# A change to a kernel

A Trainium2 kernel in Tile. Each change is traced through the code before it is run; then its result is given, and at the end why.

## The inputs

From the reference program:

~~~python
kernel_name = 'mk_xattn_ffn_d1_seqx_r4_ed9e60'
~~~

The reference program's inputs, by name, type and shape:

~~~text
x: float32 [2, 1024, 256]
ctx_1024: float32 [2, 154, 256]
L0_xattn_Wq: float32 [16, 256, 16]
L0_xattn_bq: float32 [16, 16]
L0_xattn_Wk: float32 [16, 256, 16]
L0_xattn_bk: float32 [16, 16]
L0_xattn_Wv: float32 [16, 256, 16]
L0_xattn_bv: float32 [16, 16]
L0_xattn_Wo: float32 [256, 256]
L0_xattn_bo: float32 [256]
L0_ffn_router_w: float32 [8, 256]
L0_ffn_w1: float32 [8, 1024, 256]
L0_ffn_w2: float32 [8, 256, 1024]
~~~

## The kernel

This version passes the check below.

~~~python
from contextlib import ExitStack
import concourse.bass as bass
import concourse.tile as tile
from concourse import mybir
from concourse._compat import with_exitstack
from concourse.masks import make_identity
F32 = mybir.dt.float32
AF = mybir.ActivationFunctionType
ALU = mybir.AluOpType
AX = mybir.AxisListType
PSUM = bass.MemoryType.PSUM
P = 128
B, S, D = 2, 1024, 256
H, DK = 16, 16
SC = 154
KC = SC // 2
E, FF, TOPK = 8, 1024, 2
EPS = 1e-5
NT = B * S // P
TB = 4
NB = NT // TB
DC = D // P
HC = FF // P
HPC = P // DK
NR = B * S
RPT = NR // P
LAST = E * RPT
NJ = TOPK * NR // P + E - 1
FULL = {n: TOPK * n * TB - E + 1 for n in (2, 3, 4)}
NOBODY = 1 << 20
I32 = mybir.dt.int32
QJ = 4
QG = H // QJ
QR = P // QJ
SM = P
SX = SC - P
@with_exitstack
def kernel_body(
    ctx: ExitStack,
    tc: tile.TileContext,
    x: bass.AP,
    cx: bass.AP,
    wq: bass.AP,
    wk: bass.AP,
    wv: bass.AP,
    wo: bass.AP,
    bq: bass.AP,
    bk: bass.AP,
    bv: bass.AP,
    bo: bass.AP,
    rw: bass.AP,
    w1: bass.AP,
    w2: bass.AP,
    out: bass.AP,
):
    nc = tc.nc
    const = ctx.enter_context(tc.tile_pool(name="const", bufs=1))
    work = ctx.enter_context(tc.tile_pool(name="work", bufs=2))
    ps = ctx.enter_context(tc.tile_pool(name="ps", bufs=2, space=PSUM))
    def ps_two(name):
        return ps.tile([P, 2, 512], F32, tag="two", name=name, bufs=2)
    def ps_one(shape, name):
        return ps.tile(shape, F32, tag="one", name=name, bufs=3)
    def ps_y(shape, name):
        return ps.tile(shape, F32, tag="y", name=name, bufs=1)
    def temp(shape, name):
        return work.tile(shape, F32, tag="et", name=name, bufs=4)
    cx_sb = temp([P, B, D], "cx_sb")
    cxr_sb = temp([SX, B, D], "cxr_sb")
    rows = cx.rearrange("(b s) d -> s b d", b=B)
    nc.sync.dma_start(out=cx_sb, in_=rows[0:SM])
    nc.sync.dma_start(out=cxr_sb, in_=rows[SM:SC])
    x_sb = []
    for n in range(NB):
        t = const.tile([P, TB, D], F32, name=f"x_sb{n}")
        x_sb.append(t)
    def load_x(n):
        rows = x[n * TB * P : (n + 1) * TB * P, :]
        nc.sync.dma_start(out=x_sb[n], in_=rows.rearrange("(i p) d -> p i d", p=P))
    def load(ap, shape, name):
        t = const.tile(shape, F32, name=name)
        nc.sync.dma_start(out=t, in_=ap)
        return t
    wk_sb = temp([P, DC, D], "wk_sb")
    nc.sync.dma_start(out=wk_sb, in_=wk)
    load_x(0)
    bkp = const.tile([P, QG], F32, name="bkp")
    bqp = const.tile([P, QG], F32, name="bqp")
    nc.vector.memset(bkp, 0.0)
    nc.vector.memset(bqp, 0.0)
    for src, dst in ((bk, bkp), (bq, bqp)):
        for j in range(QJ):
            for half in range(QG // DC):
                r = (half * QJ + j) * DK
                nc.sync.dma_start(
                    out=dst[j * QR : j * QR + DK, half : QG : QG // DC], in_=src[r : r + DK, :]
                )
    wv_sb = work.tile([P, DC, D], F32, tag="er", name="wv_sb", bufs=1)
    nc.sync.dma_start(out=wv_sb, in_=wv)
    wq_sb = temp([P, DC, D], "wq_sb")
    nc.sync.dma_start(out=wq_sb, in_=wq)
    bv_sb = load(bv.partition_broadcast(P), [P, D], "bv_sb")
    for n in range(1, NB):
        load_x(n)
    wop = const.tile([P, DC, D], F32, name="wop")
    for j in range(QJ):
        for gg in range(2):
            r = (gg * QJ + j) * DK
            nc.sync.dma_start(
                out=wop[j * QR + gg * DK : j * QR + (gg + 1) * DK, :, :], in_=wo[r : r + DK, :, :]
            )
    bo_sb = load(bo.partition_broadcast(P), [P, D], "bo_sb")
    rw_sb = load(rw, [P, DC, E], "rw_sb")
    ident = const.tile([P, P], F32, name="ident")
    make_identity(nc, ident)
    below = const.tile([P, P], F32, name="below")
    nc.gpsimd.memset(below, 1.0)
    nc.gpsimd.affine_select(
        out=below, in_=below, compare_op=ALU.is_gt, fill=0.0, base=0,
        pattern=[[1, P]], channel_multiplier=-1,
    )
    ones = const.tile([P, P], F32, name="ones")
    nc.gpsimd.memset(ones, 1.0)
    tok = const.tile([P, NT], I32, name="tok")
    nc.gpsimd.iota(tok, pattern=[[P, NT]], base=0, channel_multiplier=1)
    first = const.tile([P, E], F32, name="first")
    nc.gpsimd.iota(
        first, pattern=[[NR, E]], base=0, channel_multiplier=0,
        allow_small_or_imprecise_dtypes=True,
    )
    before = const.tile([P, E, E], F32, name="before")
    nc.gpsimd.memset(before, 1.0)
    nc.gpsimd.affine_select(
        out=before, in_=before, compare_op=ALU.is_gt, fill=0.0, base=0,
        pattern=[[1, E], [-1, E]], channel_multiplier=0,
    )
    upto = const.tile([P, E, E], F32, name="upto")
    nc.gpsimd.memset(upto, 1.0)
    nc.gpsimd.affine_select(
        out=upto, in_=upto, compare_op=ALU.is_ge, fill=0.0, base=0,
        pattern=[[1, E], [-1, E]], channel_multiplier=0,
    )
    many = const.tile([1, 2, RPT], F32, name="many")
    for k, base in enumerate((1, P)):
        nc.gpsimd.iota(
            many[:, k, :], pattern=[[P, RPT]], base=base, channel_multiplier=0,
            allow_small_or_imprecise_dtypes=True,
        )
    jth = const.tile([1, NJ], F32, name="jth")
    nc.gpsimd.iota(
        jth, pattern=[[1, NJ]], base=0, channel_multiplier=0,
        allow_small_or_imprecise_dtypes=True,
    )
    eps_sb = const.tile([P, 1], F32, name="eps_sb")
    nc.gpsimd.memset(eps_sb, EPS)
    dram = ctx.enter_context(tc.tile_pool(name="dram", bufs=1, space=bass.MemoryType.DRAM))
    x2n_d = dram.tile([NR, D], F32, name="x2n_d")
    tab_d = dram.tile([(LAST + 1) * P, 2], F32, name="tab_d")
    nobody = work.tile([P, LAST + 1, 2], F32, tag="hT", name="nobody")
    nc.gpsimd.memset(nobody, 0.0)
    nc.gpsimd.memset(nobody.bitcast(I32)[:, :, 0:1], NOBODY)
    nc.sync.dma_start(out=tab_d.rearrange("(p a) c -> p a c", p=P), in_=nobody)
    w2_sb = const.tile([P, E, HC * D], F32, name="w2_sb")
    def load_w2(e):
        nc.sync.dma_start(out=w2_sb[:, e, :], in_=w2[e].rearrange("p h d -> p (h d)"))
    def moments(mv, i, src):
        st = work.tile([P, nc.vector.BN_STATS_DIM], F32, tag="st", name="st", bufs=4)
        nc.vector.bn_stats(out=st, in_=src)
        nc.vector.bn_aggr(out=mv[:, i, :], in_=st)
    def inverse_deviation(mv, n, name):
        sd = work.tile([P, n], F32, tag=f"sd{name}", name=f"sd{name}")
        nc.scalar.activation(sd, mv[:, :, 1], AF.Sqrt, bias=eps_sb)
        r = work.tile([P, n], F32, tag=f"rs{name}", name=f"rs{name}")
        nc.vector.reciprocal(r, sd)
        return r
    def normalized(eng, src, mv, r, i):
        xn = work.tile([P, D], F32, tag="xn", name="xn", bufs=4)
        eng.tensor_scalar(
            xn, src, mv[:, i, 0:1], r[:, i : i + 1], ALU.subtract, ALU.mult
        )
        return xn
    mv1 = const.tile([P, NT, 2], F32, name="mv1")
    def first_norm(n):
        for i in range(TB):
            moments(mv1, n * TB + i, x_sb[n][:, i, :])
        return inverse_deviation(mv1[:, n * TB : (n + 1) * TB, :], TB, f"a{n}")
    wqp = const.tile([P, DC, QG, QJ, QR], F32, name="wqp")
    wkp = work.tile([P, DC, QG, QJ, QR], F32, tag="hT", name="wkp")
    for eng, src, dst in ((nc.vector, wk_sb, wkp), (nc.gpsimd, wq_sb, wqp)):
        eng.memset(dst, 0.0)
        for dc in range(DC):
            eng.tensor_copy(
                dst[:, dc, :, :, 0:DK],
                src[:, dc, :].rearrange("p (g j k) -> p g j k", g=QG, j=QJ),
            )
    mark = const.tile([P, 1], F32, name="mark")
    nc.vector.tensor_reduce(out=mark, in_=ident[:, DK::QR], axis=AX.X, op=ALU.add)
    nc.vector.tensor_scalar(bkp, bkp, mark, None, ALU.add)
    nc.vector.tensor_scalar(bqp, bqp, DK**-0.5, None, ALU.mult)
    cxT = work.tile([P, DC, B, SC], F32, tag="u", name="cxT", bufs=1)
    for dc in range(DC):
        tp = ps_one([P, B, SC], f"tpc{dc}")
        for b in range(B):
            cols = slice(dc * P, (dc + 1) * P)
            nc.tensor.transpose(tp[:, b, 0:SM], cx_sb[:, b, cols], ident)
            nc.tensor.transpose(tp[:, b, SM:SC], cxr_sb[:, b, cols], ident[:SX, :SX])
        nc.vector.tensor_copy(cxT[:, dc], tp)
    kaug = const.tile([P, B, QG, SC], F32, name="kaug")
    for g in range(QG):
        kp = ps_one([P, B, SC], f"kp{g}")
        for dc in range(DC):
            nc.tensor.matmul(
                kp, wkp[:, dc, g].rearrange("p j k -> p (j k)"), cxT[:, dc],
                start=dc == 0, stop=dc == DC - 1,
            )
        nc.scalar.activation(kaug[:, :, g, :], kp, AF.Identity, bias=bkp[:, g : g + 1])
    krem = const.tile([P, B, QG, QJ, QR], F32, name="krem")
    nc.gpsimd.memset(krem, 0.0)
    for j in range(QJ):
        r = slice(j * QR, (j + 1) * QR)
        for b in range(B):
            nc.gpsimd.tensor_copy(krem[r, b, :, j, 0:SX], kaug[r, b, :, SM:SC])
    vaug = const.tile([P, B, QG, QJ, QR], F32, name="vaug")
    nc.gpsimd.memset(vaug, 1.0)
    vrem = const.tile([P, B, QG, QJ, QR], F32, name="vrem")
    nc.gpsimd.memset(vrem, 0.0)
    cxrT = work.tile([P, DC, B, QJ, QR], F32, tag="w", name="cxrT", bufs=1)
    nc.gpsimd.memset(cxrT, 0.0)
    for b in range(B):
        for dc in range(DC):
            nc.vector.tensor_copy(
                cxrT[:, dc, b, :, 0:SX],
                cxT[:, dc, b, SM:SC].unsqueeze(1).to_broadcast([P, QJ, SX]),
            )
    bv_v = bv_sb.rearrange("p (g j k) -> p g j k", g=QG, j=QJ)
    for b in range(B):
        vp = ps_one([P, D], f"vp{b}")
        for dc in range(DC):
            nc.tensor.matmul(
                vp, cxT[:, dc, b, 0:SM], wv_sb[:, dc, :], start=dc == 0, stop=dc == DC - 1
            )
        nc.vector.tensor_tensor(
            vaug[:, b, :, :, 0:DK], vp.rearrange("p (g j k) -> p g j k", g=QG, j=QJ), bv_v,
            ALU.add,
        )
        vr = ps_one([P, D], f"vr{b}")
        for dc in range(DC):
            nc.tensor.matmul(
                vr, cxrT[:, dc, b].rearrange("p j k -> p (j k)"), wv_sb[:, dc, :],
                start=dc == 0, stop=dc == DC - 1,
            )
        vr_v = vr.rearrange("p (g j k) -> p g j k", g=QG, j=QJ)
        for j in range(QJ):
            r = slice(j * QR, j * QR + SX)
            nc.vector.tensor_tensor(
                vrem[r, b, :, j, 0:DK], vr_v[r, :, j, :], bv_v[r, :, j, :], ALU.add
            )
            nc.vector.memset(vrem[r, b, :, j, DK:QR], 1.0)
    rs1 = [first_norm(n) for n in range(NB)]
    state: dict = {}
    def prep_norm(n):
        state["xn", n] = [
            normalized(nc.gpsimd, x_sb[n][:, i, :], mv1[:, n * TB : (n + 1) * TB, :], rs1[n], i)
            for i in range(TB)
        ]
    def flip_half(n, key, to, dc):
        if dc == 0:
            state[to, n] = work.tile([P, DC, TB * P], F32, tag="xT", name=f"{to}{n}", bufs=1)
        dst = state[to, n]
        tp = ps_one([P, TB * P], f"{to}{n}_{dc}")
        for i, src in enumerate(state[key, n]):
            nc.tensor.transpose(
                tp[:, i * P : (i + 1) * P], src[:, dc * P : (dc + 1) * P], ident
            )
        if dc % 2:
            nc.scalar.copy(dst[:, dc, :], tp)
        else:
            nc.vector.tensor_copy(dst[:, dc, :], tp)
    negmax = const.tile([P, TB, QG, QJ, QR], F32, name="negmax")
    nc.gpsimd.memset(negmax, 0.0)
    def prep_q(n, g):
        if g == 0:
            state["q", n] = work.tile([P, QG, TB * P], F32, tag="q", name=f"q{n}")
        xnT = state["xnT", n]
        qp = ps_one([P, TB * P], f"qp{n}_{g}")
        for dc in range(DC):
            nc.tensor.matmul(
                qp, wqp[:, dc, g].rearrange("p j k -> p (j k)"), xnT[:, dc, :],
                start=dc == 0, stop=dc == DC - 1,
            )
        nc.scalar.activation(
            state["q", n][:, g, :], qp, AF.Identity, bias=bqp[:, g : g + 1], scale=DK**-0.5
        )
    def maxima(n, i, half):
        b, q = n * TB * P // S, state["q", n]
        g0 = half * 2
        sc = [ps_two(f"mx{n}_{i}_{half}_{pair}") for pair in range(2)]
        for gg in range(2):
            for j in range(QJ):
                r = slice(j * QR, j * QR + DK)
                nc.tensor.matmul(
                    sc[j // 2][:, j % 2, gg * SC : (gg + 1) * SC],
                    q[r, g0 + gg, i * P : (i + 1) * P], kaug[r, b, g0 + gg, :],
                    start=True, stop=True,
                )
        for pair in range(2):
            nc.vector.tensor_reduce(
                out=negmax[:, i, g0 : g0 + 2, pair * 2 : pair * 2 + 2, DK].rearrange(
                    "p g j -> p j g"
                ),
                in_=sc[pair][:, :, 0 : 2 * SC].rearrange("p j (g s) -> p j g s", g=2),
                axis=AX.X, op=ALU.max, negate=True,
            )
    def lower(n, g):
        q = state["q", n]
        tp = ps_one([P, TB * P], f"nm{n}_{g}")
        for i in range(TB):
            nc.tensor.transpose(
                tp[:, i * P : (i + 1) * P],
                negmax[:, i, g].rearrange("p j k -> p (j k)"), ident,
            )
        nc.vector.tensor_tensor(q[:, g, :], q[:, g, :], tp, ALU.add)
    def exps(n, g):
        b, q = n * TB * P // S, state["q", n]
        st = [ps_two(f"st{n}_{g}_{pair}") for pair in range(2)]
        for j in range(QJ):
            r = slice(j * QR, j * QR + DK + 1)
            nc.tensor.matmul(
                st[j // 2][:, j % 2, :], kaug[r, b, g, 0:SM], q[r, g, :], start=True, stop=True
            )
        for pair in range(2):
            et = temp([P, 2, TB * P], f"et{n}_{g}_{pair}")
            nc.scalar.activation(et, st[pair], AF.Exp)
            state["et", n, g, pair] = et
    def last_exps(n, half):
        b, q = n * TB * P // S, state["q", n]
        st = ps_two(f"sr{n}_{half}")
        for gg in range(2):
            g = half * 2 + gg
            nc.tensor.matmul(
                st[:, gg, :], krem[:, b, g].rearrange("p j k -> p (j k)"), q[:, g, :],
                start=True, stop=True,
            )
        et = work.tile([P, 2, TB * P], F32, tag="er", name=f"er{n}_{half}", bufs=1)
        nc.scalar.activation(et, st, AF.Exp)
        state["er", n, half] = et
    def values(n, g):
        b, half, gg = n * TB * P // S, g // 2, g % 2
        if g == 0:
            state["catT", n] = work.tile([P, DC, TB * P], F32, tag="catT", name=f"catT{n}", bufs=1)
        if gg == 0:
            state["u", n, half] = work.tile([P, 2, TB * P], F32, tag="u", name=f"u{n}_{half}", bufs=1)
        u = state["u", n, half]
        av = ps_one([P, TB * P], f"av{n}_{g}")
        nc.tensor.matmul(
            av, vrem[:, b, g].rearrange("p j k -> p (j k)"), state["er", n, half][:, gg, :],
            start=True, stop=False,
        )
        for j in range(QJ):
            nc.tensor.matmul(
                av[j * QR : (j + 1) * QR, :], vaug[:, b, g, j, :],
                state["et", n, g, j // 2][:, j % 2, :], start=False, stop=True,
            )
        nc.vector.transpose(u[:, gg, :], av)
        if gg:
            uv = u.rearrange("p g (b r) -> p b g r", r=QR)
            rd = work.tile([P, TB * P // QR, 2], F32, tag="rd", name=f"rd{n}_{half}")
            nc.vector.reciprocal(rd, uv[:, :, :, DK])
            w = work.tile([P, TB * P], F32, tag="w", name=f"w{n}_{half}", bufs=1)
            shape = [P, TB * P // QR, 2, DK]
            nc.vector.tensor_tensor(
                w.rearrange("p (b g k) -> p b g k", g=2, k=DK), uv[:, :, :, 0:DK],
                rd.unsqueeze(3).to_broadcast(shape), ALU.mult,
            )
            nc.vector.transpose(state["catT", n][:, half, :], w)
    mv2 = const.tile([P, NT, 2], F32, name="mv2")
    def add_bias(n):
        nc.gpsimd.tensor_tensor(
            x_sb[n], x_sb[n], bo_sb.unsqueeze(1).to_broadcast([P, TB, D]), ALU.add
        )
    def project(n, half):
        catT = state["catT", n]
        op = ps_one([P, 2, D], f"op{n}_{half}")
        for ii in range(2):
            i = half * 2 + ii
            for c in range(DC):
                nc.tensor.matmul(
                    op[:, ii, :], catT[:, c, i * P : (i + 1) * P], wop[:, c, :],
                    start=c == 0, stop=c == DC - 1,
                )
        two = slice(half * 2, half * 2 + 2)
        nc.vector.tensor_tensor(x_sb[n][:, two, :], op, x_sb[n][:, two, :], ALU.add)
        for i in (half * 2, half * 2 + 1):
            t = n * TB + i
            acc = x_sb[n][:, i, :]
            nc.sync.dma_start(out=out[t * P : (t + 1) * P, :], in_=acc)
            moments(mv2, t, acc)
            state["acc", t] = acc
    def second_norm(n):
        mv = mv2[:, n * TB : (n + 1) * TB, :]
        r = inverse_deviation(mv, TB, "b")
        state["x2n", n] = [
            normalized(nc.vector, state.pop(("acc", n * TB + i)), mv, r, i) for i in range(TB)
        ]
    def keep_rows(n):
        for i in range(TB):
            t = n * TB + i
            nc.sync.dma_start(out=x2n_d[t * P : (t + 1) * P, :], in_=state["x2n", n][i])
    seen = const.tile([P, E], F32, name="seen")
    nc.gpsimd.memset(seen, 0.0)
    def logits(n):
        x2T = state.pop(("x2T", n))
        lp = ps_one([P, TB, E], f"lp{n}")
        for i in range(TB):
            for dc in range(DC):
                nc.tensor.matmul(
                    lp[:, i, :], x2T[:, dc, i * P : (i + 1) * P], rw_sb[:, dc, :],
                    start=dc == 0, stop=dc == DC - 1,
                )
        shape = [P, TB, E]
        full = [P, TB, E, E]
        def small(s, name, dt=F32):
            return work.tile(s, dt, tag=name, name=f"{name}{n}", bufs=1)
        mx = small([P, TB], "mx")
        nc.vector.tensor_reduce(out=mx, in_=lp, axis=AX.X, op=ALU.max)
        pr = small(shape, "pr")
        nc.vector.tensor_tensor(pr, lp, mx.unsqueeze(2).to_broadcast(shape), ALU.subtract)
        nc.scalar.activation(pr, pr, AF.Exp)
        sm = small([P, TB], "sm")
        nc.vector.tensor_reduce(out=sm, in_=pr, axis=AX.X, op=ALU.add)
        nc.vector.reciprocal(sm, sm)
        nc.vector.tensor_tensor(pr, pr, sm.unsqueeze(2).to_broadcast(shape), ALU.mult)
        pj = pr.unsqueeze(2).to_broadcast(full)
        pe = pr.unsqueeze(3).to_broadcast(full)
        gt = work.tile(full, F32, tag="xn", name=f"gt{n}", bufs=4)
        nc.vector.tensor_tensor(gt, pj, pe, ALU.is_gt)
        eq = work.tile(full, F32, tag="xn", name=f"eq{n}", bufs=4)
        nc.vector.tensor_tensor(eq, pj, pe, ALU.is_equal)
        nc.vector.tensor_tensor(eq, eq, before.unsqueeze(1).to_broadcast(full), ALU.mult)
        nc.vector.tensor_tensor(gt, gt, eq, ALU.add)
        rank = small(shape, "rank")
        nc.vector.tensor_reduce(out=rank, in_=gt, axis=AX.X, op=ALU.add)
        took = small(shape, "took")
        nc.vector.tensor_scalar(took, rank, float(TOPK), None, ALU.is_lt)
        base = small(shape, "base")
        for i in range(TB):
            nc.vector.tensor_copy(base[:, i, :], seen)
            nc.vector.tensor_tensor(seen, seen, took[:, i, :], ALU.add)
        state["routed", n] = pr, rank, took, base
    def place(n):
        pr, rank, took, base = state.pop(("routed", n))
        shape = [P, TB, E]
        def small(s, name, dt=F32):
            return work.tile(s, dt, tag=name, name=f"{name}{n}", bufs=1)
        pp = ps_one([P, TB, E], f"pp{n}")
        nc.tensor.matmul(pp, below, took, start=True, stop=False)
        nc.tensor.matmul(pp, ones, base, start=False, stop=True)
        row = small(shape, "row")
        nc.vector.tensor_tensor(row, pp, first.unsqueeze(1).to_broadcast(shape), ALU.add)
        rows = small([P, TB, TOPK], "rows")
        entry = work.tile([P, TB, TOPK, 2], F32, tag="entry", name=f"entry{n}")
        for k in range(TOPK):
            one = small(shape, f"one{k}")
            nc.vector.tensor_scalar(one, rank, float(k), None, ALU.is_equal)
            pick = small(shape, f"pick{k}")
            nc.vector.tensor_tensor(pick, one, row, ALU.mult)
            nc.vector.tensor_reduce(out=rows[:, :, k], in_=pick, axis=AX.X, op=ALU.add)
            nc.vector.tensor_tensor(pick, one, pr, ALU.mult)
            nc.vector.tensor_reduce(out=entry[:, :, k, 1], in_=pick, axis=AX.X, op=ALU.add)
            nc.vector.tensor_copy(
                entry.bitcast(I32)[:, :, k, 0], tok[:, n * TB : (n + 1) * TB]
            )
        rows_i = work.tile([P, TB, TOPK], I32, tag="rows_i", name=f"rows_i{n}")
        nc.vector.tensor_copy(rows_i, rows)
        for i in range(TB):
            for k in range(TOPK):
                ins = nc.gpsimd.indirect_dma_start(
                    out=tab_d,
                    out_offset=bass.IndirectOffsetOnAxis(ap=rows_i[:, i, k : k + 1], axis=0),
                    in_=entry[:, i, k, :],
                    in_offset=None,
                )
                tc.declare_no_dep(ins.ins, group="table", reason="distinct rows")
                tc.add_to_no_dep_group("table", ins.ins)
    done = const.tile([1, E + 1], F32, name="done")
    nc.gpsimd.memset(done, 0.0)
    def plan(first_j, count, full):
        np_ = ps_one([P, E], f"np{first_j}")
        nc.tensor.matmul(np_, ones, seen, start=True, stop=True)
        def small(s, name, dt=F32):
            return work.tile(s, dt, tag=name, name=f"{name}{first_j}", bufs=1)
        num = small([1, E], "num")
        nc.vector.tensor_copy(num, np_[0:1, :])
        cmp = small([1, E, RPT], "cmp")
        nc.vector.tensor_tensor(
            cmp, num.unsqueeze(2).to_broadcast([1, E, RPT]),
            many[:, int(full)].unsqueeze(1).to_broadcast([1, E, RPT]), ALU.is_ge,
        )
        til = small([1, E], "til")
        nc.vector.tensor_reduce(out=til, in_=cmp, axis=AX.X, op=ALU.add)
        nc.vector.tensor_tensor(til, til, done[:, 0:E], ALU.subtract)
        part = small([1, E, E], "part")
        nc.vector.tensor_tensor(
            part, til.unsqueeze(1).to_broadcast([1, E, E]), upto[0:1], ALU.mult
        )
        end = small([1, E], "end")
        nc.vector.tensor_reduce(out=end, in_=part, axis=AX.X, op=ALU.add)
        over = work.tile([1, NJ, E], F32, tag="over", name=f"over{first_j}", bufs=1)[:, 0:count, :]
        nc.vector.tensor_tensor(
            over, jth[:, 0:count].unsqueeze(2).to_broadcast([1, count, E]),
            end.unsqueeze(1).to_broadcast([1, count, E]), ALU.is_ge,
        )
        which = const.tile([1, 2, count], F32, name=f"which{first_j}")
        nc.vector.tensor_reduce(out=which[:, 0, :], in_=over, axis=AX.X, op=ALU.add)
        nc.vector.tensor_scalar(which[:, 0, :], which[:, 0, :], float(E - 1), None, ALU.min)
        skip = small([1, E], "skip")
        nc.vector.tensor_scalar(skip, til, -1.0, float(RPT), ALU.mult, ALU.add)
        nc.vector.tensor_tensor(skip, skip, done[:, 0:E], ALU.subtract)
        nc.vector.tensor_tensor(skip, skip, done[:, 1 : E + 1], ALU.add)
        nc.vector.tensor_tensor(
            over, over, skip.unsqueeze(1).to_broadcast([1, count, E]), ALU.mult
        )
        nc.vector.tensor_reduce(out=which[:, 1, :], in_=over, axis=AX.X, op=ALU.add)
        nc.vector.scalar_tensor_tensor(
            out=which[:, 1, :], in0=jth[:, 0:count], scalar=done[:, 0:1], in1=which[:, 1, :],
            op0=ALU.add, op1=ALU.add,
        )
        nc.vector.tensor_scalar(which[:, 1, :], which[:, 1, :], float(LAST), None, ALU.min)
        which_i = const.tile([1, 2, count], I32, name=f"which_i{first_j}")
        nc.vector.tensor_copy(which_i, which)
        for k in range(count):
            state["which", first_j + k] = which_i[:, :, k : k + 1]
        if full:
            nc.vector.tensor_tensor(end, end, til, ALU.subtract)
            nc.vector.tensor_scalar(end, end, -1.0, float(count), ALU.mult, ALU.add)
            nc.vector.tensor_scalar(end, end, 0.0, None, ALU.max)
            nc.vector.tensor_tensor(end, end, til, ALU.min)
            nc.vector.tensor_tensor(done[:, 0:E], done[:, 0:E], end, ALU.add)
    SP, PE = mybir.EngineType.SP, mybir.EngineType.PE
    xg = [const.tile([P, D], F32, name=f"xg{i}") for i in range(3)]
    ag = [const.tile([P, D], F32, name=f"ag{i}") for i in range(3)]
    for t in xg + ag:
        nc.gpsimd.memset(t, 0.0)
    ents = const.tile([P, NJ, 2], F32, name="ents")
    def chosen(j, row, engine, most):
        return nc.values_load(
            state["which", j][0:1, row, :], engines=[engine], min_val=0, max_val=most,
            skip_runtime_bounds_check_because="clamped by plan()",
        )
    def entries(j):
        tile_ = chosen(j, 1, SP, LAST)
        nc.sync.dma_start(out=ents[:, j, :], in_=tab_d[bass.ds(tile_ * P, P), :])
    def row_of(j):
        return bass.IndirectOffsetOnAxis(ap=ents.bitcast(I32)[:, j, 0:1], axis=0)
    def reach(j):
        return next((n * TB * P for n, count in sorted(FULL.items()) if j < count), NR)
    def fetch_weights(j):
        e = chosen(j, 0, SP, E - 1)
        w1t = work.tile([P, DC, FF], F32, tag="w1", name=f"w1_{j}")
        nc.sync.dma_start(out=w1t, in_=w1[bass.ds(e, 1)].rearrange("e p c f -> p (e c) f"))
        state["w1", j] = w1t
    def fetch_rows(j):
        nc.gpsimd.indirect_dma_start(
            out=xg[j % 3], out_offset=None, in_=x2n_d[0 : reach(j), :], in_offset=row_of(j),
            bounds_check=reach(j) - 1, oob_is_err=False,
        )
    def flip_rows(j):
        xgT = work.tile([P, DC, P], F32, tag="xgT", name=f"xgT{j}")
        tp = ps_one([P, DC, P], f"xgt{j}")
        for dc in range(DC):
            nc.tensor.transpose(tp[:, dc, :], xg[j % 3][:, dc * P : (dc + 1) * P], ident)
        nc.vector.tensor_copy(xgT, tp)
        state["xgT", j] = xgT
    def expand(j, half):
        if half == 0:
            state["hT", j] = work.tile([P, HC, P], F32, tag="hT", name=f"hT{j}")
        w1t, xgT, hT = state["w1", j], state["xgT", j], state["hT", j]
        hp = ps_one([P, HC // 2, P], f"hp{j}_{half}")
        for q in range(HC // 2):
            hc = half * (HC // 2) + q
            for dc in range(DC):
                nc.tensor.matmul(
                    hp[:, q, :], w1t[:, dc, hc * P : (hc + 1) * P], xgT[:, dc, :],
                    start=dc == 0, stop=dc == DC - 1,
                )
        nc.scalar.activation(hT[:, half * (HC // 2) : (half + 1) * (HC // 2), :], hp, AF.Gelu)
    def gather_sum(j):
        if j < FULL[NB]:
            return
        nc.gpsimd.indirect_dma_start(
            out=ag[j % 3], out_offset=None, in_=out[0 : reach(j), :], in_offset=row_of(j),
            bounds_check=reach(j) - 1, oob_is_err=False,
        )
    def contract(j, half):
        hT = state["hT", j]
        if half == 0:
            state["e", j] = chosen(j, 0, PE, E - 1)
            state["yp", j] = ps_y([P, D], f"yp{j}")
        e, yp = state["e", j], state["yp", j]
        flat = w2_sb.rearrange("p e f -> p (e f)")
        for hc in range(half * (HC // 2), (half + 1) * (HC // 2)):
            nc.tensor.matmul(
                yp, hT[:, hc, :], flat[:, bass.ds(e * (HC * D) + hc * D, D)],
                start=hc == 0, stop=hc == HC - 1,
            )
        if half == 0:
            return
        if j < FULL[NB]:
            nc.vector.tensor_scalar(ag[j % 3], yp, ents[:, j, 1:2], None, ALU.mult)
            nc.gpsimd.indirect_dma_start(
                out=out[0 : reach(j), :], in_=ag[j % 3], in_offset=None, out_offset=row_of(j),
                bounds_check=reach(j) - 1, compute_op=ALU.add,
            )
            return
        nc.vector.scalar_tensor_tensor(
            out=ag[j % 3], in0=yp, scalar=ents[:, j, 1:2], in1=ag[j % 3],
            op0=ALU.mult, op1=ALU.add,
        )
        nc.gpsimd.indirect_dma_start(
            out=out[0 : reach(j), :], in_=ag[j % 3], in_offset=None, out_offset=row_of(j),
            bounds_check=reach(j) - 1, oob_is_err=False,
        )
    def run(steps):
        for what, *args in steps:
            what(*args)
    def flips(n, key, to):
        return [(flip_half, n, key, to, dc) for dc in range(DC)]
    def middle(n):
        p, m = n - 1, n + 1
        old, new, newer = n > 0, m < NB, m + 1 < NB
        q = [(prep_q, m, g) for g in range(QG)] if new and n else [None] * QG
        mx = [(maxima, m, i, half) for i in range(TB) for half in range(2)] if new else [None] * 8
        x2 = flips(p, "x2n", "x2T") if old else [None] * DC
        xt = flips(m + 1, "xn", "xnT") if newer else [None] * DC
        steps = [
            (exps, n, 0), old and (values, p, QG - 1), (last_exps, n, 0), q[0],
            old and (project, p, 0), (exps, n, 1), old and (project, p, 1), q[1],
            old and (second_norm, p), q[2], mx[0], q[3], (values, n, 0), mx[1],
            old and (keep_rows, p), x2[0], (load_w2, n * 2), (exps, n, 2), x2[1], mx[2],
            old and (logits, p), newer and (prep_norm, m + 1), mx[3], (values, n, 1),
            (last_exps, n, 1), (add_bias, n), mx[4], old and (place, p), xt[0], mx[5], xt[1],
        ]
        if p in (1, 2):
            j0 = FULL.get(p, 0)
            steps += tiles_from(j0, FULL[p + 1] - j0)
        steps += [
            (load_w2, n * 2 + 1), mx[6], (exps, n, 3), mx[7], (values, n, 2),
        ] + ([(lower, m, g) for g in range(QG)] if new else [])
        return [step for step in steps if step]
    def tiles_from(j0, count):
        first = [(fetch_weights, 0), (entries, 0), (fetch_weights, 1)] if j0 == 0 else []
        rest = [(entries, j) for j in range(j0 + (j0 == 0), j0 + count)]
        return [(plan, j0, count, True)] + first + rest
    def last():
        n = NB - 1
        return [
            (values, n, QG - 1), (project, n, 0), (project, n, 1), (second_norm, n), (keep_rows, n),
        ] + flips(n, "x2n", "x2T") + [(logits, n), (place, n)]
    def experts(j0, j1, listed=()):
        def fetch(k):
            if k >= j1:
                return []
            early = [(fetch_weights, k)] if ("w1", k) not in state else []
            return early + ([] if k in listed else [(entries, k)]) + [(fetch_rows, k)]
        for j in range(j0, j1):
            first, final = j == j0, j == j1 - 1
            if first:
                yield fetch(j) + fetch(j + 1) + [(flip_rows, j)]
            yield fetch(j + 2) + [(expand, j, 0)]
            yield ([] if final else [(flip_rows, j + 1)]) + [(expand, j, 1)]
            if first:
                yield [(gather_sum, j)]
            else:
                yield [(contract, j - 1, 0)]
                yield [(contract, j - 1, 1), (gather_sum, j)]
        yield [(contract, j1 - 1, 0), (contract, j1 - 1, 1)]
    def both(steps, parts, every):
        k = 0.0
        for step in steps:
            run([step])
            k += every
            while k >= 1:
                k -= 1
                run(next(parts, []))
    with tc.manual_schedule(engines={mybir.EngineType.PE}):
        run([(prep_norm, 0)] + flips(0, "xn", "xnT") + [(prep_q, 0, g) for g in range(QG)])
        run([(prep_norm, 1), (maxima, 0, 0, 0)])
        also = flips(1, "xn", "xnT") + [(prep_q, 1, g) for g in range(QG)]
        for k in range(1, TB * 2):
            run(also[k - 1 : k] + [(maxima, 0, k // 2, k % 2)])
        run([(lower, 0, g) for g in range(QG)])
        for n in range(2):
            run(middle(n))
        n1, n2, n3 = FULL[2], FULL[3], FULL[4]
        parts = experts(0, NJ, range(n2))
        steps = middle(2)
        known = max(k for k, step in enumerate(steps) if step[0] is entries) + 1
        run(steps[:known])
        both(steps[known:], parts, 1.2)
        both(middle(3), parts, 0.8)
        both(last(), parts, 2.0)
        plan(n2, n3 - n2, True)
        for _ in range(4):
            run(next(parts))
        plan(n3, NJ - n3, False)
        for part in parts:
            run(part)
def _rows(np, a):
    return a.reshape(-1, P, a.shape[-1]).transpose(1, 0, 2)
def _laid_out(np, x, ctx_1024, Wq, bq, Wk, bk, Wv, bv, Wo, bo, router_w, w1, w2):
    def heads(w):
        return _rows(np, w.transpose(1, 0, 2).reshape(D, H * DK))
    return {
        "x": x.reshape(B * S, D),
        "cx": ctx_1024.reshape(B * SC, D),
        "wq": heads(Wq),
        "wk": heads(Wk),
        "wv": heads(Wv),
        "wo": _rows(np, Wo),
        "bq": bq.reshape(DC, P).T,
        "bk": bk.reshape(DC, P).T,
        "bv": bv.reshape(1, D),
        "bo": bo.reshape(1, D),
        "rw": _rows(np, router_w.T),
        "w1": w1.reshape(E, FF, DC, P).transpose(0, 3, 2, 1),
        "w2": w2.reshape(E, D, HC, P).transpose(0, 3, 2, 1),
    }
_INS = [
    "x", "ctx_1024", "L0_xattn_Wq", "L0_xattn_bq", "L0_xattn_Wk", "L0_xattn_bk",
    "L0_xattn_Wv", "L0_xattn_bv", "L0_xattn_Wo", "L0_xattn_bo", "L0_ffn_router_w",
    "L0_ffn_w1", "L0_ffn_w2",
]
_ORDER = ["x", "cx", "wq", "wk", "wv", "wo", "bq", "bk", "bv", "bo", "rw", "w1", "w2"]
def kernel(**inputs):
    import numpy as _np
    import concourse.bacc as _bacc
    import concourse.tile as _tile
    from concourse import mybir as _mybir
    from concourse.bass_utils import run_bass_kernel_spmd as _run
    nc = _bacc.Bacc("TRN2", target_bir_lowering=False, num_devices=1)
    laid = _laid_out(_np, *[_np.asarray(inputs[name]) for name in _INS])
    arrays, args = {}, []
    for name in _ORDER:
        a = _np.ascontiguousarray(laid[name])
        arrays[f"in_{name}_dram"] = a
        args.append(nc.dram_tensor(f"in_{name}_dram", a.shape, _mybir.dt.from_np(a.dtype), kind="ExternalInput").ap())
    args.append(nc.dram_tensor("out_0_dram", (B * S, D), _mybir.dt.float32, kind="ExternalOutput").ap())
    with _tile.TileContext(nc) as tc:
        kernel_body(tc, *args)
    r = _run(nc, [arrays], core_ids=[0])
    return r.results[0]["out_0_dram"].reshape(B, S, D)
~~~

## The check

Each version is built for the chip and then run in the instruction-level simulator with its race detector on. The run must end, and the outputs must be finite and agree with the reference within bounds. A version can fail by a data race, a semaphore race, a deadlock, NaN or inf, wrong values, a read of memory that it has not written, or a refusal by the build. The simulator fills memory that was never written with NaN and refuses most reads of bytes that still belong to an earlier tile. Tile gives a tile its slot at its first write; tiles of one tag take their slots in the order in which the code first writes them, while other ready work may be reordered; a deadlock over slots is found when the kernel is built.

## Change 1, to the kernel above

~~~diff
--- before.py
+++ after.py
@@ -27,6 +27,7 @@
 LAST = E * RPT
 NJ = TOPK * NR // P + E - 1
 FULL = {n: TOPK * n * TB - E + 1 for n in (2, 3, 4)}
+FREE = FULL[2]
 NOBODY = 1 << 20
 I32 = mybir.dt.int32
 QJ = 4
@@ -167,9 +168,11 @@
         st = work.tile([P, nc.vector.BN_STATS_DIM], F32, tag="st", name="st", bufs=4)
         nc.vector.bn_stats(out=st, in_=src)
         nc.vector.bn_aggr(out=mv[:, i, :], in_=st)
-    def inverse_deviation(mv, n, name):
+    def deviation(mv, n, name):
         sd = work.tile([P, n], F32, tag=f"sd{name}", name=f"sd{name}")
         nc.scalar.activation(sd, mv[:, :, 1], AF.Sqrt, bias=eps_sb)
+        return sd
+    def inverse(sd, n, name):
         r = work.tile([P, n], F32, tag=f"rs{name}", name=f"rs{name}")
         nc.vector.reciprocal(r, sd)
         return r
@@ -183,7 +186,7 @@
     def first_norm(n):
         for i in range(TB):
             moments(mv1, n * TB + i, x_sb[n][:, i, :])
-        return inverse_deviation(mv1[:, n * TB : (n + 1) * TB, :], TB, f"a{n}")
+        return inverse(deviation(mv1[:, n * TB : (n + 1) * TB, :], TB, f"a{n}"), TB, f"a{n}")
     wqp = const.tile([P, DC, QG, QJ, QR], F32, name="wqp")
     wkp = work.tile([P, DC, QG, QJ, QR], F32, tag="hT", name="wkp")
     for eng, src, dst in ((nc.vector, wk_sb, wkp), (nc.gpsimd, wq_sb, wqp)):
@@ -297,7 +300,7 @@
         sc = [ps_two(f"mx{n}_{i}_{half}_{pair}") for pair in range(2)]
         for gg in range(2):
             for j in range(QJ):
-                r = slice(j * QR, j * QR + DK)
+                r = slice(j * QR, (j + 1) * QR)
                 nc.tensor.matmul(
                     sc[j // 2][:, j % 2, gg * SC : (gg + 1) * SC],
                     q[r, g0 + gg, i * P : (i + 1) * P], kaug[r, b, g0 + gg, :],
@@ -324,7 +327,7 @@
         b, q = n * TB * P // S, state["q", n]
         st = [ps_two(f"st{n}_{g}_{pair}") for pair in range(2)]
         for j in range(QJ):
-            r = slice(j * QR, j * QR + DK + 1)
+            r = slice(j * QR, (j + 1) * QR)
             nc.tensor.matmul(
                 st[j // 2][:, j % 2, :], kaug[r, b, g, 0:SM], q[r, g, :], start=True, stop=True
             )
@@ -396,9 +399,11 @@
             nc.sync.dma_start(out=out[t * P : (t + 1) * P, :], in_=acc)
             moments(mv2, t, acc)
             state["acc", t] = acc
+    def second_root(n):
+        state["sd", n] = deviation(mv2[:, n * TB : (n + 1) * TB, :], TB, "b")
     def second_norm(n):
         mv = mv2[:, n * TB : (n + 1) * TB, :]
-        r = inverse_deviation(mv, TB, "b")
+        r = inverse(state["sd", n], TB, "b")
         state["x2n", n] = [
             normalized(nc.vector, state.pop(("acc", n * TB + i)), mv, r, i) for i in range(TB)
         ]
@@ -418,7 +423,6 @@
                     start=dc == 0, stop=dc == DC - 1,
                 )
         shape = [P, TB, E]
-        full = [P, TB, E, E]
         def small(s, name, dt=F32):
             return work.tile(s, dt, tag=name, name=f"{name}{n}", bufs=1)
         mx = small([P, TB], "mx")
@@ -426,6 +430,13 @@
         pr = small(shape, "pr")
         nc.vector.tensor_tensor(pr, lp, mx.unsqueeze(2).to_broadcast(shape), ALU.subtract)
         nc.scalar.activation(pr, pr, AF.Exp)
+        state["pr", n] = pr
+    def choose(n):
+        pr = state["pr", n]
+        shape = [P, TB, E]
+        full = [P, TB, E, E]
+        def small(s, name, dt=F32):
+            return work.tile(s, dt, tag=name, name=f"{name}{n}", bufs=1)
         sm = small([P, TB], "sm")
         nc.vector.tensor_reduce(out=sm, in_=pr, axis=AX.X, op=ALU.add)
         nc.vector.reciprocal(sm, sm)
@@ -556,7 +567,8 @@
         return next((n * TB * P for n, count in sorted(FULL.items()) if j < count), NR)
     def fetch_weights(j):
         e = chosen(j, 0, SP, E - 1)
-        w1t = work.tile([P, DC, FF], F32, tag="w1", name=f"w1_{j}")
+        tag = "q" if j >= FREE and (j - FREE) % 4 < 2 else "w1"
+        w1t = work.tile([P, DC, FF], F32, tag=tag, name=f"w1_{j}")
         nc.sync.dma_start(out=w1t, in_=w1[bass.ds(e, 1)].rearrange("e p c f -> p (e c) f"))
         state["w1", j] = w1t
     def fetch_rows(j):
@@ -635,76 +647,74 @@
         steps = [
             (exps, n, 0), old and (values, p, QG - 1), (last_exps, n, 0), q[0],
             old and (project, p, 0), (exps, n, 1), old and (project, p, 1), q[1],
-            old and (second_norm, p), q[2], mx[0], q[3], (values, n, 0), mx[1],
-            old and (keep_rows, p), x2[0], (load_w2, n * 2), (exps, n, 2), x2[1], mx[2],
-            old and (logits, p), newer and (prep_norm, m + 1), mx[3], (values, n, 1),
-            (last_exps, n, 1), (add_bias, n), mx[4], old and (place, p), xt[0], mx[5], xt[1],
+            old and (second_root, p), q[2], mx[0], q[3], old and (second_norm, p),
+            old and (keep_rows, p), (values, n, 0), mx[1], x2[0], (load_w2, n * 2),
+            (exps, n, 2), x2[1], mx[2], old and (logits, p), newer and (prep_norm, m + 1), mx[3],
+            (values, n, 1), (last_exps, n, 1), old and (choose, p), (add_bias, n), mx[4], xt[0],
+            old and (place, p), mx[5], xt[1],
         ]
-        if p in (1, 2):
-            j0 = FULL.get(p, 0)
-            steps += tiles_from(j0, FULL[p + 1] - j0)
+        if p == 1:
+            steps += tiles_from(0, FULL[2])
         steps += [
             (load_w2, n * 2 + 1), mx[6], (exps, n, 3), mx[7], (values, n, 2),
         ] + ([(lower, m, g) for g in range(QG)] if new else [])
         return [step for step in steps if step]
     def tiles_from(j0, count):
-        first = [(fetch_weights, 0), (entries, 0), (fetch_weights, 1)] if j0 == 0 else []
-        rest = [(entries, j) for j in range(j0 + (j0 == 0), j0 + count)]
-        return [(plan, j0, count, True)] + first + rest
-    def last():
-        n = NB - 1
-        return [
-            (values, n, QG - 1), (project, n, 0), (project, n, 1), (second_norm, n), (keep_rows, n),
-        ] + flips(n, "x2n", "x2T") + [(logits, n), (place, n)]
-    def experts(j0, j1, listed=()):
-        def fetch(k):
-            if k >= j1:
-                return []
-            early = [(fetch_weights, k)] if ("w1", k) not in state else []
-            return early + ([] if k in listed else [(entries, k)]) + [(fetch_rows, k)]
-        for j in range(j0, j1):
-            first, final = j == j0, j == j1 - 1
-            if first:
-                yield fetch(j) + fetch(j + 1) + [(flip_rows, j)]
-            yield fetch(j + 2) + [(expand, j, 0)]
-            yield ([] if final else [(flip_rows, j + 1)]) + [(expand, j, 1)]
-            if first:
-                yield [(gather_sum, j)]
-            else:
-                yield [(contract, j - 1, 0)]
-                yield [(contract, j - 1, 1), (gather_sum, j)]
-        yield [(contract, j1 - 1, 0), (contract, j1 - 1, 1)]
+        early = [(fetch_weights, 0), (fetch_weights, 1)] if j0 == 0 else []
+        return [(plan, j0, count, True)] + early + [(entries, j) for j in range(j0, j0 + count)]
+    def experts():
+        def ahead(j):
+            weights = min(j + (2 if j + 2 < FREE else 3), NJ - 1)
+            got = [(fetch_weights, k) for k in range(j, weights + 1) if ("w1", k) not in state]
+            return got + [(fetch_rows, k) for k in range(j + 2, min(j + 3, NJ))]
+        yield [(fetch_rows, 0), (fetch_rows, 1), (flip_rows, 0)]
+        for j in range(NJ):
+            yield ahead(j) + [(expand, j, 0), (expand, j, 1)]
+            flip = [(flip_rows, j + 1)] if j + 1 < NJ else []
+            yield flip + ([(contract, j - 1, 0)] if j else [])
+            yield ([(contract, j - 1, 1)] if j else []) + [(gather_sum, j)]
+        yield [(contract, NJ - 1, 0), (contract, NJ - 1, 1)]
     def both(steps, parts, every):
         k = 0.0
         for step in steps:
             run([step])
-            k += every
+            k += every if step[0] in products else 0
             while k >= 1:
                 k -= 1
                 run(next(parts, []))
-    with tc.manual_schedule(engines={mybir.EngineType.PE}):
+    products = (exps, last_exps, values, project, flip_half, logits, place)
+    SP_, PE_ = mybir.EngineType.SP, mybir.EngineType.PE
+    ordered = {SP_, PE_, mybir.EngineType.DVE, mybir.EngineType.Activation}
+    with tc.manual_schedule(engines=ordered):
         run([(prep_norm, 0)] + flips(0, "xn", "xnT") + [(prep_q, 0, g) for g in range(QG)])
         run([(prep_norm, 1), (maxima, 0, 0, 0)])
         also = flips(1, "xn", "xnT") + [(prep_q, 1, g) for g in range(QG)]
         for k in range(1, TB * 2):
             run(also[k - 1 : k] + [(maxima, 0, k // 2, k % 2)])
         run([(lower, 0, g) for g in range(QG)])
-        for n in range(2):
+        for n in range(NB - 1):
             run(middle(n))
         n1, n2, n3 = FULL[2], FULL[3], FULL[4]
-        parts = experts(0, NJ, range(n2))
-        steps = middle(2)
-        known = max(k for k, step in enumerate(steps) if step[0] is entries) + 1
-        run(steps[:known])
-        both(steps[known:], parts, 1.2)
-        both(middle(3), parts, 0.8)
-        both(last(), parts, 2.0)
-        plan(n2, n3 - n2, True)
-        for _ in range(4):
+        parts = experts()
+        steps = middle(NB - 1)
+        run(steps[:4])
+        both(steps[4:], parts, 1.0)
+        run(tiles_from(n1, n2 - n1))
+        n = NB - 1
+        both(
+            [(values, n, QG - 1), (project, n, 0), (project, n, 1), (second_root, n),
+             (second_norm, n), (keep_rows, n)] + flips(n, "x2n", "x2T")
+            + [(logits, n), (choose, n), (place, n)],
+            parts, 2.0,
+        )
+        run([(plan, n2, n3 - n2, True)])
+        for _ in range(3):
             run(next(parts))
-        plan(n3, NJ - n3, False)
+        run([(plan, n3, NJ - n3, False)] + [(entries, j) for j in range(n2, n2 + 4)])
+        later = iter(range(n2 + 4, NJ))
         for part in parts:
             run(part)
+            run([(entries, j) for j, _ in zip(later, range(1))])
 def _rows(np, a):
     return a.reshape(-1, P, a.shape[-1]).transpose(1, 0, 2)
 def _laid_out(np, x, ctx_1024, Wq, bq, Wk, bk, Wv, bv, Wo, bo, router_w, w1, w2):
~~~

### Trace

**Step 1. Inventory.**
- `FREE = FULL[2]`: new constant, 2·2·4−8+1 = 9.
- `inverse_deviation` is split into `deviation` (tag `sd…`) and `inverse` (tag `rs…`); `first_norm` calls both.
- `maxima` and `exps`: the operand rows of `q` and `kaug` grow to 32 per group.
- `second_root` is new and leaves `state["sd", n]`; `second_norm` reads it.
- `logits` is cut after the Exp. The rest becomes `choose`, with `gt` and `eq` in tag `xn` (bufs 4).
- `fetch_weights`: some `w1t` tiles move to tag `q`.
- `middle`: step order altered; `tiles_from` only for p == 1.
- `experts`, `both` and the tail are rewritten.
- `manual_schedule` now orders SP, PE, DVE and Activation.

**Step 2. Wider rows.** Do rows 17..31 of a group hold anything nonzero? `wkp` and `wqp` are memset to 0.0 and filled only in `0:DK`. `bkp` gets `mark`, which is 1 only where p % 32 = 16. So `kaug` is 1 in row 16 and 0 above it. `q` is 0 from row 16 up until `lower`, which adds `negmax`, memset to 0.0 and written only at column `DK`. The added products are zero, and a 32-row operand starting at 0/32/64/96 is a legal row tile. Closed.

**Step 3. The split of the deviation.** `second_root(p)` precedes `second_norm(p)` in both lists, and `mv2` is filled by `project(p, 1)` before it. Tag `sdb` has the pool's 2 buffers. Each name has a writer before its reader.

**Step 4. Tag `q` shared with weights.** `q` is [P,4,512] fp32 = 8192 bytes; `w1t` is [P,2,1024] = 8192 bytes, so no growth. The order in the tag begins: q0, q1, q2, q3, w1_9, w1_10, w1_13, w1_14. `ahead(7)` has j+2 = 9, so it fetches 9 and 10. In the tail, products give 12 parts in `middle(3)` (parts 0..11) and 14 in the last list (12..25); `ahead(7)` is part 22, after `exps(3,3)`. q2 and q3 have been used up by then. w1_11 at `ahead(8)` replaces w1_7, already expanded. w1_13 at `ahead(10)` replaces w1_9. This reuse has no backward dependence.

**Step 5. Plans and entries.** `ahead(3)`, in part 10, needs weights up to 5; `plan(0, 9, True)` covers 0..8. `tiles_from(9, 8)` runs before part 12, and `choose(2)` precedes it while `choose(3)` follows, so `seen` holds three blocks. For k ≥ 21, `entries(k)` follows part 29+(k−21), while `fetch_rows(k)` is in part 3k−5: for 21, 29 against 58; for 38, 46 against 109. The indices are supplied in time.

**Step 6. Tag `er` and tag `et`.** `values(n,0)` still precedes `exps(n,2)`, `values(n,1)` precedes `last_exps(n,1)` and `exps(n,3)`, and `values(p,3)` precedes `last_exps(n,0)` and `exps(n,1)`. Four `et` slots and one `er` slot suffice.

**Step 7. Tag `xn`, four slots, in `middle(1)`.** Here p = 0, m = 2, and `newer` is 3 < 4, true. Does every new tile find a slot released by work that is not behind it? The first writes in code order are:
- `second_norm(0)`: four x2n tiles. Their readers are `keep_rows(0)`, x2[0] and x2[1], all before the next writer.
- `prep_norm(3)`: four tiles, written by `nc.gpsimd`. They now fill all four slots.
- `choose(0)`: `gt`, then `eq`.

Before the change `gt` and `eq` lay inside `logits(p)`, which comes before `prep_norm(m+1)`, so they took slots of finished x2n tiles. Now `(choose, p)` stands after `prep_norm(m+1)`. `gt` therefore needs one of the four tiles of `state["xn", 3]` to be released.

**Step 8. Who releases those tiles.** They are read by `flips(m + 1, "xn", "xnT")`, which is xt[0] and xt[1]. Each `flip_half` loops over all four sources and takes one 128-column half, so no tile is free before its transpose in xt[1]. The list reads `old and (choose, p), (add_bias, n), mx[4], xt[0], old and (place, p), mx[5], xt[1]`. Both flips lie behind `choose`.

**Step 9. Can xt[1] run first?** It is PE work, and PE is in `ordered`, so it follows `place(0)` on that queue. `place` issues `nc.tensor.matmul(pp, below, took, start=True, stop=False)`. `took` comes from `rank`, reduced from `gt`, all in `choose(0)` on DVE. The cycle is: `gt` waits for a slot freed by xt[1]; xt[1] waits behind `place(0)` on PE; `place(0)` waits for `took`; `took` waits for `gt`.

**Step 10. Ways out tested.** Could `gt` take its slot before `prep_norm(3)`? Tiles of one tag are first written in code order, so no. Could DVE skip `gt`? DVE is ordered as well, and `took` depends on `gt` by data anyway. Skipping would not help: xt[1] waits behind `place(0)` on PE, and `place(0)` waits for `took`. `state["xn", n]` is read nowhere else, so no earlier release exists. The cycle does not depend on data values.

**Step 11. Does another iteration show it?** In `middle(0)` `old` is false, so there is no `choose`. In `middle(2)` and `middle(3)` `newer` is false, so `gt` follows x2n tiles already used. Only `middle(1)` closes the ring, and it is always built.

**Step 12. Remaining place: partial `w2_sb`.** `contract(0, …)` and `contract(1, …)` come before `(load_w2, 7)`. Tiles are listed in expert order, so j = 0 and 1 address low experts, and seven experts are already loaded when `contract(0, …)` runs. No definite fault follows there, and it lies after the block in `middle(1)`.

**Step 13. Weighing.** The ring of steps 7 to 9 is certain on every schedule, and it concerns slots, so the build should find it before any simulation. Nothing earlier was found that would refuse an operand. The forecast is a deadlock over the `xn` slots.

Verdict before the run: it deadlocks (chance of passing: 3 in 100).

### Result

The version deadlocked.

~~~text
DeadlockException: Deadlock detected!
Tile gt0_973 (needed by I-974, InstTensorTensor from kernel.py::447) is waiting for a slot of tag 'xn' of pool 'work' (bufs=4); all of that tag's slots are held by xn_932, xn_934, xn_936, xn_938.
If the tiles on a line above must be live at the same time, raise bufs= for their tag or give some of them another tag.
  line 758, in kernel: with _tile.TileContext(nc) as tc:
~~~

## Trying a fix

Steps 7 to 9 found this. `gt0_973` is `gt` of `choose(0)`; `xn_932`, `xn_934`, `xn_936` and `xn_938` are the four tiles of `prep_norm(3)`, which fill the four slots of `xn`. The repair must let `choose` claim its slots before `prep_norm(m + 1)`.

~~~diff
--- before.py
+++ after.py
@@ -650,6 +650,7 @@
             old and (second_root, p), q[2], mx[0], q[3], old and (second_norm, p),
             old and (keep_rows, p), (values, n, 0), mx[1], x2[0], (load_w2, n * 2),
-            (exps, n, 2), x2[1], mx[2], old and (logits, p), newer and (prep_norm, m + 1), mx[3],
-            (values, n, 1), (last_exps, n, 1), old and (choose, p), (add_bias, n), mx[4], xt[0],
+            (exps, n, 2), x2[1], mx[2], old and (logits, p), mx[3],
+            (values, n, 1), (last_exps, n, 1), old and (choose, p),
+            newer and (prep_norm, m + 1), (add_bias, n), mx[4], xt[0],
             old and (place, p), mx[5], xt[1],
         ]
~~~

`gt` and `eq` now take slots of x2n tiles whose readers, `keep_rows(0)` and both x2 flips, stand earlier. The next four tiles wait only for those readers and for `choose(0)`, and xt[0] still follows them. No tile is added, so space is unchanged. The remaining risk is a fault hidden behind the block, in the rewritten expert order or in `w2_sb` being partly loaded. The walked slot orders close, so passing is likely. Chance of passing: 83 in 100.

The patched version read memory that it had not written, or went out of bounds.

~~~text
RuntimeError: Attempt to read data for sbuf tensor ents_329 (id: 77) accessed memory that's uninitialized
~~~

### A second try, on top of the first

The slot deadlock is gone, and a fault that it hid now shows. The message says that `ents_329` was read where nothing had been written; it names no column. The tail fills the table with `run([(entries, j) for j, _ in zip(later, range(1))])`. `zip` draws from `later` first. It pairs 21 with 0, then draws 22, finds `range(1)` exhausted and drops 22. The next part lists 23 and drops 24, so every even index from 22 to 38 is never loaded. `fetch_rows(22)` reads `ents` column 22 through `row_of(j)`. Step 5 assumed one index per part. Nothing earlier is missing: `entries` covers 0..8, 9..16 and 17..20. The repair must draw exactly one index per part. With `range(1)` first, `zip` stops before it draws a second.

~~~diff
--- before.py
+++ after.py
@@ -716,5 +716,5 @@
         for part in parts:
             run(part)
-            run([(entries, j) for j, _ in zip(later, range(1))])
+            run([(entries, j) for _, j in zip(range(1), later)])
 def _rows(np, a):
     return a.reshape(-1, P, a.shape[-1]).transpose(1, 0, 2)
~~~

Index k from 21 on is now loaded after part 29 + (k − 21), and `fetch_rows(k)` stands in part 3k − 5: 30 against 61 for 22, and 46 against 109 for 38. All 39 columns of `ents` are then written before use. Nine more loads enter the SP queue, each waiting on plans and table writes that stand earlier. Wrong values in the last tiles remain possible, but no line found points to them. Chance of passing: 91 in 100.

The patched version passed the check.

The run confirms that both faults are cured for the check; the patched version was not run on a chip. The `zip` hunk passed together with the moved `prep_norm`. After the move, two of the `xn` tiles of `prep_norm(3)` wait until `choose(0)` has read `gt` and `eq` for the last time. "must let `choose` claim its slots before" is too narrow: another tag for `gt` and `eq`, if SBUF has room for it, would also open the ring. Nor "must" a part draw exactly one index; more would serve.

## Why change 1 failed

Two rules decide the case. The first is Tile's slot rule, stated in the check: tiles of one tag are first written in code order. The kernel before the change was protected because `logits` wrote `gt` and `eq` before `prep_norm`.

The second is Python's: `zip` draws its arguments from left to right and discards what it has drawn when a later one is exhausted. The kernel before the change advanced no index iterator, since `tiles_from` listed `entries(k)` for k up to 16 and `experts` placed each later `entries(k)` ahead of its `fetch_rows(k)`.

On a chip. The build stops while the instructions are being ordered, so no program exists and nothing reaches a chip.

The trace in hindsight. Steps 7 to 9 decided it, and the message of the deadlock confirms the tile, tag and four holders.

Step 5 is false where it says that `entries(k)` follows part 29+(k−21) for every k from 21 (it holds for 21 alone), in "for 38, 46 against 109" and in "The indices are supplied in time." From 21 to 38 only the nine odd indices reach `entries`. The trace did not see that second fault; it showed once the deadlock was gone. In the patched version the step's part numbers hold.

Step 12 gives no count for "j = 0 and 1 address low experts", but its conclusion stands: the first plan covers 1024 tokens and 2048 choices, at most 1024 of them for expert 7, so experts 0 to 6 hold at least two full tiles; its load order recounts correctly. The remaining counts, parts 0..11 and 12..25 included, hold.

To carry over. When a step is split and its second half moves past another writer of the same tag, list that tag's first writes in the new order, and check that the slot's last reader is not queued behind work that needs the waiting tile. For an index iterator advanced inside `zip`, check which argument is drawn first.
